# A change to a kernel

A Trainium2 kernel in raw Bass. Each change is traced through the code before it is run; then its result is given, and at the end why.

## The inputs

The reference program's inputs, by name, type and shape:

~~~text
x: float32 [3125, 128]
src: int32 [53125]
dst: int32 [53125]
edge_attr_128: float32 [53125, 128]
edge_weight: float32 [53125]
L0_gnn_weight: float32 [128, 128]
L1_gnn_u: float32 [1, 16]
L1_gnn_W1: float32 [272, 128]
L1_gnn_b1: float32 [128]
L1_gnn_g1: float32 [128]
L1_gnn_be1: float32 [128]
L1_gnn_W2: float32 [128, 128]
L1_gnn_b2: float32 [128]
L1_gnn_g2: float32 [128]
L1_gnn_be2: float32 [128]
L1_gnn_W3: float32 [128, 128]
L1_gnn_b3: float32 [128]
~~~

## The kernel

This version passes the check below. Parts that the changes do not touch are left out, as marked.

~~~python
from contextlib import ExitStack
import concourse.bass as bass
from concourse import mybir
F32 = mybir.dt.float32
I32 = mybir.dt.int32
F16 = mybir.dt.float16
ALU = mybir.AluOpType
ACT = mybir.ActivationFunctionType
AX = mybir.AxisListType
P = 128
N_NODES = 3125
N_EDGES = 53125
D = 128
D_U = 16
W = 125
TILES = N_NODES // W
J = 18
WIN = P * J
COLS = TILES * J
ROW = N_EDGES // W
SAMPLE = 25
NS = ROW // SAMPLE
B = TILES + 1
SLOTS = TILES + 1
PARTS = 2
W_SCALE = 4096.0
FIELDS = 2 + PARTS
GROUP = 4
BATCHES = -(-SLOTS // GROUP)
RING = 4
PAIR = 2
FIRST = 5
ON_ACT = 12
STAGES = 4
ROUND = 12582912.0
EPS = 1e-5
FJ = ROW // TILES
assert TILES * W == N_NODES and W * ROW == N_EDGES and FJ * TILES == ROW and NS * SAMPLE == ROW
def wait_count(engine, semaphore, count):
    if isinstance(count, int) and count <= 0:
        return
    engine.wait_ge(semaphore, count)
ARENA = RING * J * D + PAIR * (P * J // 2 + FIELDS * B * J // 2 + J * W) + ON_ACT * W
def gnn(nc, x, src, dst, edge_attr, edge_weight, w0, u, w1, b1, g1, be1, w2, b2, g2, be2, w3, b3, out):
    with ExitStack() as ctx:
        def sb(name, shape, dt=F32):
            return ctx.enter_context(nc.sbuf_tensor(name, shape, dt))
        def bank(name):
            return ctx.enter_context(nc.psum_tensor(name, [P, 512], F32))
        def sem(name):
            return ctx.enter_context(nc.semaphore(name))
# ... lines 52 to 60 left out
        before = sb("before", [P, P], F16)
        ident, ident16 = sb("ident", [P, P]), sb("ident16", [P, P], F16)
        dst_all = sb("dst_all", [W, ROW], I32)
        win_dst = sb("win_dst", [P, TILES, J], I32)
        win_src = sb("win_src", [P, TILES, J], I32)
        win_w = sb("win_w", [P, TILES, J])
        x_sb = sb("x_sb", [W, TILES, D])
        w0_sb, w1x_sb, w1a_sb, w2_sb, w3_sb = (sb(n, [D, D]) for n in ("w0_sb", "w1x_sb", "w1a_sb", "w2_sb", "w3_sb"))
        w1u_sb = sb("w1u_sb", [D_U + 1, D])
        u_col = sb("u_col", [D_U, 1])
        u_rep = sb("u_rep", [D_U + 1, W])
        b2_sb, b3_sb = sb("b2_sb", [1, D]), sb("b3_sb", [1, D])
        g1_sb, be1_sb, g2_sb, be2_sb = (sb(n, [D, 1]) for n in ("g1_sb", "be1_sb", "g2_sb", "be2_sb"))
# ... lines 74 to 82 left out
        dst_lo1 = sb("dst_lo1", [P, TILES, J])
# ... lines 84 to 90 left out
        def carve(parts, shape, dt=F32):
# ... lines 92 to 102 left out
            return flat
        attr = [carve(P, [J * D]) for _ in range(RING)]
        at_rank = [carve(P, [P, J], F16) for _ in range(PAIR)]
        values = [carve(P, [FIELDS, B * J], F16) for _ in range(PAIR)]
        at_node = [carve(P, [J, W]) for _ in range(PAIR)]
        distance = carve(P, [ON_ACT, W])
        assert (TILES - 1) % RING == 0
        taken[0] = J * D
        tgt1h, weighted = [None, None], [None, None]
        tgt1h[0], src1h = carve(P, [W, SLOTS], F16), carve(P, [W, SLOTS], F16)
        weighted[0] = [carve(P, [W, SLOTS], F16) for _ in range(PARTS)]
        assert taken[0] <= RING * J * D
        taken[0] = RING * J * D
        tgt1h[1] = carve(P, [W, SLOTS], F16)
        weighted[1] = [carve(P, [W, SLOTS], F16) for _ in range(PARTS)]
# ... lines 118 to 125 left out
        in_set = [sb(f"in_set{i}", [P, B, J], F16) for i in range(PAIR)]
        count = [sb(f"count{i}", [P, B, J], F16) for i in range(PAIR)]
        own_count = sb("own_count", [P, B, J], F16)
        records = sb("records", [P, TILES + 1, FIELDS, SLOTS], F16)
        agg1 = sb("agg1", [D, TILES, W])
        extra0 = sb("extra0", [P, TILES, D])
        x1_kept = extra0[0:W]
        lo1_now = [sb(f"lo1_now{i}", [P, J]) for i in range(PAIR)]
        cover = sb("cover", [P, 2])
        covered = sb("covered", [P, 2])
        flag_f = sb("flag_f", [1, 2])
        flag = sb("flag", [1, 1], I32)
        x_own = [sb(f"x_own{i}", [W, D]) for i in range(PAIR)]
        agg1_own = sb("agg1_own", [D, W])
        agg0_t = sb("agg0_t", [D, W])
        to_norm = sb("to_norm", [W, STAGES, D])
        normed = sb("normed", [W, STAGES - 1, D])
        turned = sb("turned", [D, STAGES - 1, W])
        result = [sb(f"result{i}", [W, D]) for i in range(PAIR)]
# ... lines 145 to 153 left out
        gen1_ps, gen0_ps = banks[4], banks[5]
        names = """iota ones before ident zeroed eps dst_in sampled below below_n start_sum start_f start bucket_end node_no
            x_in weights_in u_rep setup in_set count base own_count rank at_rank values at_node lo1_now distance at_node_act
            rec_mm agg1_mm records agg1 cover cover_sum flag_f flag
            tgt1h src1h weighted adj_mm adj agg_mm agg0 x_own agg1_own
            layer_mm relu sums stats mean_var std rstd normed turn_mm turned kept
            gen_turn gen_zeroed gen_in gen_x gen_dve gen_at gen_mm gen_step gen_done""".split()
        s = {n: sem(f"s_{n}") for n in names}
        s_out = [sem(f"s_out{i}") for i in range(PAIR)]
        s_window_in = [sem(f"s_window_in{i}") for i in range(2)]
        s_window_w_in = [sem(f"s_window_w_in{i}") for i in range(2)]
        s_attr_in = [sem(f"s_attr_in{i}") for i in range(RING)]
        x_by_tile = x.rearrange("(t w) f -> w t f", w=W)
        out_by_tile = out.rearrange("(t w) f -> t w f", w=W)
        n_weights = 14
        n_setup = 24
        def window(flat, at):
            return flat[bass.ds(at, WIN)].rearrange("(p j) -> p j", j=J)
        def cols(t, g):
            return t[:, bass.ds(g, 1), :].rearrange("p a j -> p (a j)")
        ORDER = [[0, 1, 2, 0, 1, 2, 0], [1, 2, 0, 1, 2, 0, 1]]
        def used_before(p, q):
            line = ORDER[p] + ORDER[1 - p] + ORDER[p][:q]
            return next(k for k in range(1, 2 * BATCHES) if line[-k] == ORDER[p][q])
        def slots_of(q):
            return range(q * GROUP, min((q + 1) * GROUP, SLOTS))
        def edge_windows(engine, step):
            for g in range(FIRST):
                step(g, g % RING)
            with engine.Fori(0, (TILES - FIRST) // RING) as turn:
                for k in range(FIRST, FIRST + RING):
                    step(turn * RING + k, k % RING)
        def tile_steps(engine, step):
            def at(b, p, low):
                step(b, p, low < TILES, max(0, low - TILES), min(low, STAGES))
            for b in range(STAGES):
                at(b, b % 2, b)
            with engine.Fori(STAGES // 2, TILES // 2) as pair:
                for p in range(2):
                    step(pair * 2 + p, p, True, 0, STAGES)
            for b in range(TILES - 1, TILES + STAGES):
                at(b, b % 2, b)
        def load_columns(engine, to, of, part, landed):
            low, high = ((0, FIRST), (FIRST, TILES))[part]
            with engine.Fori(low, high) as g:
                at = engine.value_load(start[0:1, bass.ds(g, 1)], min_val=0, max_val=N_EDGES - WIN)
                engine.dma_start(cols(to, g), window(of, at)).then_inc(landed[part], 16)
        block = ctx.enter_context(nc.Block())
        @block.gpsimd
        def _(pool):
            nc.gpsimd.iota(bucket_no[:], pattern=[[1, B], [0, J]], base=1, channel_multiplier=0,
                           allow_small_or_imprecise_dtypes=True).then_inc(s["iota"], 1)
            nc.gpsimd.iota(threshold[:], pattern=[[W, TILES]], base=0, channel_multiplier=0,
                           allow_small_or_imprecise_dtypes=True).then_inc(s["iota"], 1)
            nc.gpsimd.memset(ones[:], 1.0).then_inc(s["ones"], 1)
            nc.gpsimd.iota(window_no[:], pattern=[[1, TILES], [0, J]], base=0, channel_multiplier=0,
                           allow_small_or_imprecise_dtypes=True).then_inc(s["iota"], 1)
            nc.gpsimd.memset(second_half[:, :, 0:J // 2], 0.0).then_inc(s["iota"], 1)
            nc.gpsimd.iota(second_half[:, :, J // 2:J], pattern=[[-1, TILES], [0, J - J // 2]], base=TILES,
                           channel_multiplier=0, allow_small_or_imprecise_dtypes=True).then_inc(s["iota"], 1)
            nc.gpsimd.memset(scan_mask[:, :, 1:J], 1.0).then_inc(s["iota"], 1)
            nc.gpsimd.memset(scan_mask[:, :, 0:1], 0.0).then_inc(s["iota"], 1)
            nc.gpsimd.memset(before[:], 1.0).then_inc(s["before"], 1)
            pool.wait_ge(s["before"], 1)
            nc.gpsimd.affine_select(out=before[:], in_=before[:], compare_op=ALU.is_ge, fill=0.0, base=-1,
                                    pattern=[[1, P]], channel_multiplier=-1).then_inc(s["before"], 1)
            nc.gpsimd.memset(ident16[:], 0.0).then_inc(s["ident"], 1)
            pool.wait_ge(s["ident"], 1)
            nc.gpsimd.affine_select(out=ident16[:], in_=ident16[:], compare_op=ALU.not_equal, fill=1.0, base=0,
                                    pattern=[[-1, P]], channel_multiplier=1).then_inc(s["ident"], 1)
            pool.wait_ge(s["start"], 1)
            load_columns(pool, win_w, edge_weight, 0, s_window_w_in)
            nc.gpsimd.iota(rank_no[:], pattern=[[1, P], [0, J]], base=1, channel_multiplier=0,
                           allow_small_or_imprecise_dtypes=True).then_inc(s["iota"], 1)
            nc.gpsimd.iota(node_no_f[:], pattern=[[1, W]], base=1, channel_multiplier=0,
                           allow_small_or_imprecise_dtypes=True).then_inc(s["iota"], 1)
            load_columns(pool, win_w, edge_weight, 1, s_window_w_in)
            nc.gpsimd.iota(node_no[:], pattern=[[1, W], [0, SLOTS]], base=0, channel_multiplier=0,
                           allow_small_or_imprecise_dtypes=True).then_inc(s["node_no"], 1)
            nc.gpsimd.memset(ident[:], 0.0).then_inc(s["ident"], 1)
            pool.wait_ge(s["ident"], 3)
            nc.gpsimd.affine_select(out=ident[:], in_=ident[:], compare_op=ALU.not_equal, fill=1.0, base=0,
                                    pattern=[[-1, P]], channel_multiplier=1).then_inc(s["ident"], 1)
            nc.gpsimd.memset(extra0[:], 0.0).then_inc(s["zeroed"], 1)
            nc.gpsimd.memset(records[:, TILES, :, :], 0.0).then_inc(s["zeroed"], 1)
            nc.gpsimd.memset(eps[:], EPS).then_inc(s["eps"], 1)
            pool.wait_ge(s["flag"], 1)
            general = pool.value_load(flag[0:1, 0:1], min_val=0, max_val=P + 1)
            with pool.If(general > 0):
                with pool.Fori(0, TILES) as q:
                    pool.wait_ge(s["gen_in"], 64 * (q + 1))
                    pool.sem_inc(s["gen_turn"], 1)
                    for j in range(FJ):
                        nc.gpsimd.indirect_dma_start(
                            out=gen_x[:, j, :], out_offset=None, in_=x[:, :],
                            in_offset=bass.IndirectOffsetOnAxis(ap=gen_dst[:, j:j + 1], axis=0),
                        ).then_inc(s["gen_x"], 16)
                    pool.wait_ge(s["gen_step"], TILES * (q + 1))
        @block.sync
        def _(sp):
            sp.dma_start(dst_all[:], dst.rearrange("(p c) -> p c", c=ROW)).then_inc(s["dst_in"], 16)
            sp.wait_ge(s["start"], 1)
            def load_features(g, k):
                at = sp.value_load(start[0:1, bass.ds(g, 1)], min_val=0, max_val=N_EDGES - WIN)
                wait_count(sp, s["agg1_mm"], g - RING + 1)
                sp.dma_start(attr[k], edge_attr[bass.ds(at, WIN), :].rearrange("(p j) f -> p (j f)", j=J)) \
                  .then_inc(s_attr_in[k], 16)
            load_columns(sp, win_src, src, 0, s_window_in)
            for k in range(RING):
                load_features(k, k)
            load_columns(sp, win_src, src, 1, s_window_in)
            with sp.Fori(1, TILES // RING) as turn:
                for k in range(RING):
                    load_features(turn * RING + k, k)
            load_features(TILES - 1, 0)
            sp.wait_ge(s["flag"], 1)
            general = sp.value_load(flag[0:1, 0:1], min_val=0, max_val=P + 1)
            with sp.If(general > 0):
                with sp.Fori(0, TILES) as q:
                    for to, of in ((gen_src, src), (gen_dst, dst), (gen_w, edge_weight)):
                        sp.dma_start(to, of.rearrange("(p c) -> p c", c=ROW)[:, bass.ds(q * FJ, FJ)]) \
                          .then_inc(s["gen_in"], 16)
                    sp.dma_start(gen_attr, edge_attr.rearrange("(p c) f -> p c f", c=ROW)[:, bass.ds(q * FJ, FJ), :]) \
                      .then_inc(s["gen_in"], 16)
                    sp.wait_ge(s["gen_step"], TILES * (q + 1))
                    sp.sem_inc(s["gen_turn"], 1)
            def store(b, p, new, lo, hi):
                if hi == STAGES:
                    sp.wait_ge(s["normed"], b)
                    sp.dma_start(out_by_tile[bass.ds(b - STAGES, 1), :, :].rearrange("a w f -> (a w) f"),
                                 result[p][:]).then_inc(s_out[p], 16)
            tile_steps(sp, store)
            sp.wait_ge(s_out[0], 16 * (TILES - TILES // 2))
            sp.wait_ge(s_out[1], 16 * (TILES // 2))
        @block.scalar
        def _(act):
            act.wait_ge(s["start"], 1)
            load_columns(act, win_dst, dst, 0, s_window_in)
            load_columns(act, win_dst, dst, 1, s_window_in)
            act.dma_start(x_sb[:], x_by_tile).then_inc(s["x_in"], 16)
            for to, of in ((w0_sb[:], w0), (w1x_sb[:], w1[0:D, :]), (w1a_sb[:], w1[D:2 * D, :]), (w2_sb[:], w2),
                           (w3_sb[:], w3), (w1u_sb[0:D_U, :], w1[2 * D:2 * D + D_U, :]),
                           (w1u_sb[D_U:D_U + 1, :], b1.rearrange("(a n) -> a n", a=1)),
                           (u_col[:], u.rearrange("a n -> n a")),
                           (b2_sb[:], b2.rearrange("(a n) -> a n", a=1)), (b3_sb[:], b3.rearrange("(a n) -> a n", a=1)),
                           (g1_sb[:], g1.rearrange("(n a) -> n a", a=1)), (be1_sb[:], be1.rearrange("(n a) -> n a", a=1)),
                           (g2_sb[:], g2.rearrange("(n a) -> n a", a=1)), (be2_sb[:], be2.rearrange("(n a) -> n a", a=1))):
                act.dma_start(to, of).then_inc(s["weights_in"], 16)
            act.wait_ge(s["iota"], 9)
            act.wait_ge(s["ones"], 1)
            def keep(g, k):
                p = k % PAIR
                if isinstance(g, int) and g == 0:
                    act.wait_ge(s["setup"], n_setup)
                if isinstance(g, int) and g == FIRST - 1:
                    act.wait_ge(s["setup"], 2 * n_setup)
                wait_count(act, s["distance"], g - PAIR + 1)
                nc.scalar.activation(lo1_now[p][:], cols(dst_lo1, g), ACT.Copy).then_inc(s["lo1_now"], 1)
                act.wait_ge(s["lo1_now"], g + 1)
                wait_count(act, s["at_node_act"], g)
                for j in range(ON_ACT):
                    i = nc.scalar.activation(distance[:, j, :], node_no_f[:], ACT.Abs, scale=-1.0,
                                             bias=lo1_now[p][:, j:j + 1])
                i.then_inc(s["distance"], 1)
                act.wait_ge(s["distance"], g + 1)
                wait_count(act, s["agg1_mm"], g - PAIR + 1)
                nc.scalar.activation(at_node[p][:, 0:ON_ACT, :], distance[:], ACT.Relu, scale=-1.0,
                                     bias=ones[:, 0:1]).then_inc(s["at_node_act"], 1)
                if not (isinstance(g, int) and g == 0):
                    keep_sums(g - 1, 1 - p)
            def keep_sums(g, p):
                act.wait_ge(s["rec_mm"], g + 1)
                by_field = rec_ps[p][:, 0:FIELDS * B].rearrange("p (f b) -> p f b", b=B)
                nc.scalar.activation(
                    records[:, 0:TILES, :, bass.ds(g, 1)].rearrange("p t f a -> p f (t a)"),
                    by_field[:, :, 0:TILES], ACT.Copy).then_inc(s["records"], 1)
                nc.scalar.activation(
                    records[:, bass.ds(g, 1), :, TILES:SLOTS].rearrange("p a f c -> p (a f) c"),
                    by_field[:, :, TILES:B], ACT.Copy).then_inc(s["records"], 1)
                act.wait_ge(s["agg1_mm"], g + 1)
                nc.scalar.activation(cols(agg1, g), agg1_ps[p][:, 0:W], ACT.Copy).then_inc(s["agg1"], 1)
            edge_windows(act, keep)
            keep_sums(TILES - 1, (TILES - 1) % PAIR)
            act.wait_ge(s["flag"], 1)
            general = act.value_load(flag[0:1, 0:1], min_val=0, max_val=P + 1)
            with act.If(general > 0):
                act.wait_ge(s["gen_done"], 1)
            act.wait_ge(s["x_in"], 16)
            act.wait_ge(s["weights_in"], 16 * n_weights)
            act.wait_ge(s["eps"], 1)
            def tile(b, p, new, lo, hi):
                def keep_adj(q):
                    if not new:
                        return
                    k = ORDER[p][q]
                    n = len(slots_of(q)) * W
                    act.wait_ge(s["adj_mm"], BATCHES * b + q + 1)
                    if not isinstance(b, int) or BATCHES * b + q >= used_before(p, q):
                        act.wait_ge(s["agg_mm"], BATCHES * b + q - used_before(p, q) + 1)
                    nc.scalar.activation(adj[k][:, 0:n], adj_ps[k][0:W, 0:n], ACT.Copy).then_inc(s["adj"], 1)
                keep_adj(0)
                if new:
                    wait_count(act, s["agg_mm"], BATCHES * (b - 1))
                    nc.scalar.activation(x_own[p][:], x_sb[:, bass.ds(b, 1), :].rearrange("p a f -> p (a f)"),
                                         ACT.Copy).then_inc(s["x_own"], 1)
                if lo <= 1 < hi:
                    wait_count(act, s["layer_mm"], b - 1)
                    nc.scalar.activation(agg1_own[:], cols(agg1, b - 2), ACT.Copy).then_inc(s["agg1_own"], 1)
                keep_adj(1)
                if hi > 1:
# ... lines 364 to 379 left out
                if low < high:
                    act.wait_ge(s["layer_mm"], b)
                    wait_count(act, s["normed"], b - 1)
                    nc.scalar.activation(to_norm[:, low:high, :], hidden_ps[:, low - 1:high - 1, :], ACT.Relu).then_inc(s["relu"], 1)
                keep_adj(3)
                keep_adj(4)
# ... lines 386 to 392 left out
            tile_steps(act, tile)
        @block.vector
        def _(dve):
            dve.wait_ge(s["dst_in"], 16)
            nc.vector.tensor_copy(sampled[:], dst_all[:].rearrange("p (n s) -> p n s", s=SAMPLE)[:, :, 0]) \
              .then_inc(s["sampled"], 1)
            dve.wait_ge(s["sampled"], 1)
            dve.wait_ge(s["iota"], 2)
            nc.vector.tensor_tensor(below[:], sampled[:].unsqueeze(1).to_broadcast([W, TILES, NS]),
                                    threshold[:].unsqueeze(2).to_broadcast([W, TILES, NS]), ALU.is_lt) \
              .then_inc(s["below"], 1)
            dve.wait_ge(s["below"], 1)
            nc.vector.tensor_reduce(below_n[:], below[:], AX.X, ALU.add).then_inc(s["below_n"], 1)
            dve.wait_ge(s["start_sum"], 1)
            nc.vector.tensor_scalar(start_f[:], start_ps[0:1, 0:TILES], float(SAMPLE), -float(SAMPLE), ALU.mult, ALU.add) \
              .then_inc(s["start_f"], 1)
            dve.wait_ge(s["start_f"], 1)
            nc.vector.tensor_scalar(start[:], start_f[:], 0.0, float(N_EDGES - WIN), ALU.max, ALU.min) \
              .then_inc(s["start"], 1)
            TT, TS, STT = nc.vector.tensor_tensor, nc.vector.tensor_scalar, nc.vector.scalar_tensor_tensor
            def prepare(part, low, high):
                c, fc = slice(low, high), slice(low * J, high * J)
                flat = "p t j -> p (t j)"
                f = [field[:, k, fc].rearrange("p (t j) -> p t j", j=J) for k in range(FIELDS)]
                n = [n_setup * part]
                def done(instruction):
                    n[0] += 1
                    instruction.then_inc(s["setup"], 1)
                def ready():
                    dve.wait_ge(s["setup"], n[0])
                dve.wait_ge(s_window_in[part], 16 * 2 * (high - low))
                done(nc.vector.tensor_copy(dst_f[:, c], win_dst[:, c]))
                done(nc.vector.tensor_copy(src_f[:, c], win_src[:, c]))
                dve.wait_ge(s_window_w_in[part], 16 * (high - low))
                done(TS(w_scaled[:, c], win_w[:, c], W_SCALE, None, ALU.mult))
                ready()
                done(TS(dst_t[:, c], dst_f[:, c], -(W - 1) / 2, 1.0 / W, ALU.add, ALU.mult))
                done(TS(src_t[:, c], src_f[:, c], -(W - 1) / 2, 1.0 / W, ALU.add, ALU.mult))
                done(nc.vector.tensor_copy(f[2], w_scaled[:, c]))
                ready()
                done(TS(dst_t[:, c], dst_t[:, c], ROUND, -ROUND, ALU.add, ALU.add))
                done(TS(src_t[:, c], src_t[:, c], ROUND, -ROUND, ALU.add, ALU.add))
                done(TT(w_rest[:, c], w_scaled[:, c], f[2], ALU.subtract))
                ready()
                done(STT(dst_lo[:, c], dst_t[:, c], -float(W), dst_f[:, c], ALU.mult, ALU.add))
                done(STT(src_lo[:, c], src_t[:, c], -float(W), src_f[:, c], ALU.mult, ALU.add))
                done(TT(valid[:, c], dst_t[:, c], window_no[:, c], ALU.is_equal))
                done(TT(own_tile[:, c], src_t[:, c], window_no[:, c], ALU.is_equal))
                done(nc.vector.tensor_copy(f[3], w_rest[:, c]))
                ready()
                done(nc.vector.tensor_copy(f[0], src_lo[:, c]))
                done(nc.vector.tensor_copy(f[1], dst_lo[:, c]))
                done(STT(dst_lo1[:, c], dst_lo[:, c], 1.0, valid[:, c], ALU.add, ALU.mult))
                done(TT(shift[:, c], own_tile[:, c], second_half[:, c], ALU.mult))
                done(TT(exact[:, c], f[2], f[3], ALU.add))
                ready()
                done(TT(bucket_f[:, c], src_t[:, c], shift[:, c], ALU.add))
                done(TT(exact[:, c], exact[:, c], w_scaled[:, c], ALU.is_equal))
                ready()
                done(TT(exact[:, c], exact[:, c], valid[:, c], ALU.mult))
                ready()
                done(STT(bucket[:, c], bucket_f[:, c], 1.0, valid[:, c], ALU.add, ALU.mult))
                done(nc.vector.tensor_reduce(covered[:, part:part + 1], exact[:, c], AX.XY, ALU.add))
                ready()
                assert n[0] == n_setup * (part + 1)
            nc.vector.memset(bucket[:, TILES, :], 0.0).then_inc(s["bucket_end"], 1)
            dve.wait_ge(s["iota"], 5)
            prepare(0, 0, FIRST)
            def set_one_hot(g, p):
                wait_count(dve, s["values"], g - PAIR + 1)
                wait_count(dve, s["count"], g - PAIR + 1)
                TT(in_set[p][:], cols(bucket, g).unsqueeze(1).to_broadcast([P, B, J]), bucket_no[:], ALU.is_equal) \
                    .then_inc(s["in_set"], 1)
            def set_count(g, p):
                dve.wait_ge(s["in_set"], g + 1)
                wait_count(dve, s["base"], g - PAIR + 1)
                nc.vector.tensor_tensor_scan(
                    count[p][:].rearrange("p b j -> p (b j)"), scan_mask[:].rearrange("p b j -> p (b j)"),
                    in_set[p][:].rearrange("p b j -> p (b j)"), 0.0, ALU.mult, ALU.add).then_inc(s["count"], 1)
            dve.wait_ge(s["iota"], 9)
            dve.wait_ge(s["bucket_end"], 1)
            set_one_hot(0, 0)
            set_count(0, 0)
            def window_step(g, k):
                p = k % PAIR
                dve.wait_ge(s["base"], g + 1)
                wait_count(dve, s["rank"], g)
                TT(own_count[:], base_ps[p][:, 0:B * J].rearrange("p (b j) -> p b j", j=J), in_set[p][:], ALU.mult) \
                    .then_inc(s["own_count"], 1)
                if isinstance(g, int) and g == FIRST - 1:
                    prepare(1, FIRST, TILES)
                set_one_hot(g + 1, 1 - p)
                dve.wait_ge(s["own_count"], g + 1)
                rank = rank_all[:, bass.ds(g * J, J)]
                nc.vector.tensor_reduce(rank, own_count[:].rearrange("p b j -> p j b"), AX.X, ALU.max) \
                    .then_inc(s["rank"], 1)
                wait_count(dve, s["rec_mm"], g - PAIR + 1)
                TT(values[p].rearrange("p f (b j) -> p f b j", j=J),
                   in_set[p][:].unsqueeze(1).to_broadcast([P, FIELDS, B, J]),
                   field[:, :, bass.ds(g * J, J)].unsqueeze(2).to_broadcast([P, FIELDS, B, J]), ALU.mult) \
                    .then_inc(s["values"], 1)
                set_count(g + 1, 1 - p)
                dve.wait_ge(s["rank"], g + 1)
                TT(at_rank[p], rank.unsqueeze(1).to_broadcast([P, P, J]), rank_no[:], ALU.is_equal) \
                    .then_inc(s["at_rank"], 1)
                wait_count(dve, s["agg1_mm"], g - PAIR + 1)
                TT(at_node[p][:, ON_ACT:J, :], node_no_f[:].unsqueeze(1).to_broadcast([P, J - ON_ACT, W]),
                   cols(dst_lo1, g)[:, ON_ACT:J].unsqueeze(2).to_broadcast([P, J - ON_ACT, W]), ALU.is_equal) \
                    .then_inc(s["at_node"], 1)
            edge_windows(dve, window_step)
            def from_records(b, k):
                one = records[:, bass.ds(b, 1), k, :].rearrange("p a c -> p (a c)")
                return one.unsqueeze(1).to_broadcast([P, W, SLOTS])
            def target_one_hot(b, p):
                wait_count(dve, s["adj_mm"], BATCHES * (b - 1))
                TT(tgt1h[p], from_records(b, 1), node_no[:], ALU.is_equal).then_inc(s["tgt1h"], 1)
            def source_one_hot(b):
                wait_count(dve, s["weighted"], PARTS * b)
                TT(src1h, from_records(b, 0), node_no[:], ALU.is_equal).then_inc(s["src1h"], 1)
            def weigh(b, p, k):
                dve.wait_ge(s["src1h"], b + 1)
                wait_count(dve, s["adj_mm"], BATCHES * (b - 1))
                TT(weighted[p][k], src1h, from_records(b, 2 + k), ALU.mult).then_inc(s["weighted"], 1)
            dve.wait_ge(s["weights_in"], 16 * n_weights)
            nc.vector.memset(u_rep[:], 1.0).then_inc(s["u_rep"], 1)
            TT(cover[:, 0:1], covered[:, 0:1], covered[:, 1:2], ALU.add).then_inc(s["cover"], 1)
            dve.wait_ge(s["rank"], TILES)
            nc.vector.tensor_reduce(cover[:, 1:2], rank_all[:], AX.X, ALU.max).then_inc(s["cover"], 1)
            dve.wait_ge(s["u_rep"], 1)
            nc.vector.tensor_copy(u_rep[0:D_U, :], u_col[:].to_broadcast([D_U, W])).then_inc(s["u_rep"], 1)
            dve.wait_ge(s["cover"], 2)
            TS(cover[:, 1:2], cover[:, 1:2], float(P), None, ALU.is_gt).then_inc(s["cover"], 1)
            dve.wait_ge(s["records"], 2 * TILES)
            dve.wait_ge(s["agg1_mm"], TILES - 1)
            dve.wait_ge(s["node_no"], 1)
# ... lines 528 to 539 left out
            dve.wait_ge(s["weighted"], PARTS)
            TT(flag[:], flag_f[:, 0:1], flag_ps[0:1, 1:2], ALU.add).then_inc(s["flag"], 1)
            dve.wait_ge(s["flag"], 1)
            general = dve.value_load(flag[0:1, 0:1], min_val=0, max_val=P + 1)
            PREP, STEP = 3, 6
            with dve.If(general > 0):
                nc.vector.memset(records[:], 0.0).then_inc(s["gen_zeroed"], 1)
                nc.vector.memset(agg1[:], 0.0).then_inc(s["gen_zeroed"], 1)
                dve.wait_ge(s["gen_zeroed"], 2)
                with dve.Fori(0, TILES) as q:
                    at = q * (PREP + STEP * TILES)
                    dve.wait_ge(s["gen_in"], 64 * (q + 1))
                    dve.wait_ge(s["gen_x"], 16 * FJ * (q + 1))
                    TS(gen_dst_f, gen_dst, 1.0, None, ALU.add).then_inc(s["gen_dve"], 1)
                    TS(gen_src_f, gen_src, 1.0, None, ALU.add).then_inc(s["gen_dve"], 1)
                    TT(gen_x, gen_x, gen_w.unsqueeze(2).to_broadcast([W, FJ, D]), ALU.mult).then_inc(s["gen_dve"], 1)
                    with dve.Fori(0, TILES) as t:
                        dve.wait_ge(s["gen_dve"], at + PREP + STEP * t)
                        nodes = node_no_f[0:W, :].unsqueeze(1).to_broadcast([W, FJ, W])
                        TT(gen_at_dst, nodes, gen_dst_f.unsqueeze(2).to_broadcast([W, FJ, W]), ALU.is_equal) \
                            .then_inc(s["gen_dve"], 1)
                        TT(gen_at_src, nodes, gen_src_f.unsqueeze(2).to_broadcast([W, FJ, W]), ALU.is_equal) \
                            .then_inc(s["gen_dve"], 1)
                        dve.wait_ge(s["gen_dve"], at + PREP + STEP * t + 2)
                        TS(gen_dst_f, gen_dst_f, -float(W), None, ALU.add).then_inc(s["gen_dve"], 1)
                        TS(gen_src_f, gen_src_f, -float(W), None, ALU.add).then_inc(s["gen_dve"], 1)
                        dve.wait_ge(s["gen_mm"], q * TILES + t + 1)
                        TT(cols(agg1, t), cols(agg1, t), gen1_ps[:, 0:W], ALU.add).then_inc(s["gen_dve"], 1)
                        TT(cols(extra0, t)[:, 0:W], cols(extra0, t)[:, 0:W], gen0_ps[:, 0:W], ALU.add).then_inc(s["gen_dve"], 1)
                        dve.wait_ge(s["gen_dve"], at + PREP + STEP * t + STEP)
                        dve.sem_inc(s["gen_step"], 1)
                TT(tgt1h[0], from_records(0, 1), node_no[:], ALU.is_equal).then_inc(s["gen_zeroed"], 1)
                for k in range(PARTS):
                    nc.vector.memset(weighted[0][k], 0.0).then_inc(s["gen_zeroed"], 1)
                dve.wait_ge(s["gen_zeroed"], 3 + PARTS)
                dve.sem_inc(s["gen_done"], 1)
            dve.wait_ge(s["x_in"], 16)
            target_one_hot(1, 1)
            def tile(b, p, new, lo, hi):
# ... lines 579 to 587 left out
                if hi > lo:
# ... lines 589 to 597 left out
                    if lo == 0 or hi == STAGES:
                        i.then_inc(s["sums"], 1)
                        dve.wait_ge(s["sums"], b if lo == 0 else b)
                    for k in [k for k in (0, 3, 1, 2) if lo <= k < hi]:
                        if k == max(lo, 1) and k < 3:
# ... lines 603 to 615 left out
                if hi > lo:
                    dve.wait_ge(s["std"], b)
                    nc.vector.reciprocal(rstd[:, lo:hi], std[:, lo:hi]).then_inc(s["rstd"], 1)
                    dve.wait_ge(s["rstd"], b)
                    if hi > 1:
# ... lines 621 to 631 left out
        def _(pe):
            MM = nc.tensor.matmul
# ... lines 634 to 638 left out
            def count_ranks(g, p):
                pe.wait_ge(s["count"], g + 1)
                wait_count(pe, s["own_count"], g - PAIR + 1)
                to = base_ps[p][:, 0:B * J].rearrange("p (b j) -> p b j", j=J)
                MM(to, before[:], count[p][:, :, J - 1:J].to_broadcast([P, B, J]), start=True, stop=False)
                MM(to, ident16[:], count[p][:], start=False, stop=True).then_inc(s["base"], 1)
            count_ranks(0, 0)
            def window_step(g, k):
# ... lines 647 to 656 left out
                pe.wait_ge(s["at_node_act"], g + 1)
                pe.wait_ge(s_attr_in[k], 16 * (g // RING + 1) if isinstance(g, int) else 16 + 4 * (g - k))
                wait_count(pe, s["agg1"], g - PAIR + 1)
                for j in range(J):
# ... lines 661 to 663 left out
            edge_windows(pe, window_step)
            pe.wait_ge(s["cover"], 3)
            MM(flag_ps[:, 0:2], ones[:], cover[:], start=True, stop=True).then_inc(s["cover_sum"], 1)
            pe.wait_ge(s["flag"], 1)
            general = pe.value_load(flag[0:1, 0:1], min_val=0, max_val=P + 1)
            with pe.If(general > 0):
# ... lines 670 to 676 left out
                pe.wait_ge(s["gen_done"], 1)
            pe.wait_ge(s["x_in"], 16)
            pe.wait_ge(s["weights_in"], 16 * n_weights)
            pe.wait_ge(s["u_rep"], 2)
            pe.wait_ge(s["ident"], 4)
            def tile(b, p, new, lo, hi):
                def blocks(q):
                    k = ORDER[p][q]
                    if q == 0:
                        pe.wait_ge(s["tgt1h"], b + 1)
                        pe.wait_ge(s["weighted"], PARTS * (b + 1))
                    if not isinstance(b, int) or BATCHES * b + q >= used_before(p, q):
                        pe.wait_ge(s["adj"], BATCHES * b + q - used_before(p, q) + 1)
                    for c, slot in enumerate(slots_of(q)):
                        for part in range(PARTS):
                            i = MM(adj_ps[k][0:W, c * W:(c + 1) * W], tgt1h[p][:, :, slot],
                                   weighted[p][part][:, :, slot], start=(part == 0), stop=(part == PARTS - 1))
                    i.then_inc(s["adj_mm"], 1)
                def aggregate(t, p, q):
                    pe.wait_ge(s["adj"], BATCHES * t + q + 1)
                    if q == 0:
                        wait_count(pe, s["agg0"], t - 1)
                        pe.wait_ge(s["x_own"], t + 1)
                    for c, slot in enumerate(slots_of(q)):
                        rows = x_sb[:, slot, :] if slot < TILES else x_own[p][:]
                        i = MM(agg0_ps[p][:, 0:W], rows, adj[ORDER[p][q]][:, c * W:(c + 1) * W],
                               start=(slot == 0), stop=(slot == SLOTS - 1))
                    i.then_inc(s["agg_mm"], 1)
# ... lines 705 to 740 left out
_INS = ["x", "src", "dst", "edge_attr_128", "edge_weight", "L0_gnn_weight", "L1_gnn_u", "L1_gnn_W1", "L1_gnn_b1",
        "L1_gnn_g1", "L1_gnn_be1", "L1_gnn_W2", "L1_gnn_b2", "L1_gnn_g2", "L1_gnn_be2", "L1_gnn_W3", "L1_gnn_b3"]
def kernel(**inputs):
# ... lines 744 to 748 left out
    for name in _INS:
        a = np.ascontiguousarray(inputs[name])
        arrays[f"in_{name}"] = a
        args.append(nc.dram_tensor(f"in_{name}", a.shape, mybir.dt.from_np(a.dtype), kind="ExternalInput").ap())
    args.append(nc.dram_tensor("out_0", (N_NODES, D), F32, kind="ExternalOutput").ap())
# ... lines 754 to 756 left out
~~~

## The check

Each version is built for the chip and then run in the instruction-level simulator with its race detector on. The run must end, and the outputs must be finite and agree with the reference within bounds. A version can fail by a data race, a semaphore race, a deadlock, NaN or inf, wrong values, a read of memory that it has not written, or a refusal by the build. The simulator fills memory that was never written with NaN and refuses most reads of bytes that still belong to an earlier tile.

## Change 1, to the kernel above

~~~diff
--- before.py
+++ after.py
@@ -29,8 +29,9 @@
 BATCHES = -(-SLOTS // GROUP)
 RING = 4
 PAIR = 2
-FIRST = 5
-ON_ACT = 12
+PART_ENDS = [3, 9, 25]
+FIRST = PART_ENDS[1]
+ON_ACT = 11
 STAGES = 4
 ROUND = 12582912.0
 EPS = 1e-5
@@ -132,7 +133,7 @@
         x1_kept = extra0[0:W]
         lo1_now = [sb(f"lo1_now{i}", [P, J]) for i in range(PAIR)]
         cover = sb("cover", [P, 2])
-        covered = sb("covered", [P, 2])
+        covered = sb("covered", [P, len(PART_ENDS)])
         flag_f = sb("flag_f", [1, 2])
         flag = sb("flag", [1, 1], I32)
         x_own = [sb(f"x_own{i}", [W, D]) for i in range(PAIR)]
@@ -160,8 +161,8 @@
             gen_turn gen_zeroed gen_in gen_x gen_dve gen_at gen_mm gen_step gen_done""".split()
         s = {n: sem(f"s_{n}") for n in names}
         s_out = [sem(f"s_out{i}") for i in range(PAIR)]
-        s_window_in = [sem(f"s_window_in{i}") for i in range(2)]
-        s_window_w_in = [sem(f"s_window_w_in{i}") for i in range(2)]
+        s_window_in = [sem(f"s_window_in{i}") for i in range(len(PART_ENDS))]
+        s_window_in_pool = [sem(f"s_window_in_pool{i}") for i in range(len(PART_ENDS))]
         s_attr_in = [sem(f"s_attr_in{i}") for i in range(RING)]
         x_by_tile = x.rearrange("(t w) f -> w t f", w=W)
         out_by_tile = out.rearrange("(t w) f -> t w f", w=W)
@@ -193,11 +194,12 @@
                     step(pair * 2 + p, p, True, 0, STAGES)
             for b in range(TILES - 1, TILES + STAGES):
                 at(b, b % 2, b)
-        def load_columns(engine, to, of, part, landed):
-            low, high = ((0, FIRST), (FIRST, TILES))[part]
+        def part_of(part):
+            return ([0] + PART_ENDS)[part], PART_ENDS[part]
+        def load_columns(engine, to, of, low, high, landed):
             with engine.Fori(low, high) as g:
                 at = engine.value_load(start[0:1, bass.ds(g, 1)], min_val=0, max_val=N_EDGES - WIN)
-                engine.dma_start(cols(to, g), window(of, at)).then_inc(landed[part], 16)
+                engine.dma_start(cols(to, g), window(of, at)).then_inc(landed, 16)
         block = ctx.enter_context(nc.Block())
         @block.gpsimd
         def _(pool):
@@ -222,12 +224,14 @@
             nc.gpsimd.affine_select(out=ident16[:], in_=ident16[:], compare_op=ALU.not_equal, fill=1.0, base=0,
                                     pattern=[[-1, P]], channel_multiplier=1).then_inc(s["ident"], 1)
             pool.wait_ge(s["start"], 1)
-            load_columns(pool, win_w, edge_weight, 0, s_window_w_in)
+            load_columns(pool, win_w, edge_weight, *part_of(0), s_window_in_pool[0])
             nc.gpsimd.iota(rank_no[:], pattern=[[1, P], [0, J]], base=1, channel_multiplier=0,
                            allow_small_or_imprecise_dtypes=True).then_inc(s["iota"], 1)
             nc.gpsimd.iota(node_no_f[:], pattern=[[1, W]], base=1, channel_multiplier=0,
                            allow_small_or_imprecise_dtypes=True).then_inc(s["iota"], 1)
-            load_columns(pool, win_w, edge_weight, 1, s_window_w_in)
+            load_columns(pool, win_w, edge_weight, *part_of(1), s_window_in_pool[1])
+            for to, of in ((win_w, edge_weight), (win_dst, dst)):
+                load_columns(pool, to, of, *part_of(2), s_window_in_pool[2])
             nc.gpsimd.iota(node_no[:], pattern=[[1, W], [0, SLOTS]], base=0, channel_multiplier=0,
                            allow_small_or_imprecise_dtypes=True).then_inc(s["node_no"], 1)
             nc.gpsimd.memset(ident[:], 0.0).then_inc(s["ident"], 1)
@@ -258,11 +262,26 @@
                 wait_count(sp, s["agg1_mm"], g - RING + 1)
                 sp.dma_start(attr[k], edge_attr[bass.ds(at, WIN), :].rearrange("(p j) f -> p (j f)", j=J)) \
                   .then_inc(s_attr_in[k], 16)
-            load_columns(sp, win_src, src, 0, s_window_in)
+            load_columns(sp, win_src, src, *part_of(0), s_window_in[0])
             for k in range(RING):
                 load_features(k, k)
-            load_columns(sp, win_src, src, 1, s_window_in)
-            with sp.Fori(1, TILES // RING) as turn:
+            for to, of in ((win_src, src), (win_dst, dst)):
+                load_columns(sp, to, of, *part_of(1), s_window_in[1])
+            low, high = part_of(2)
+            for k in range(RING):
+                load_features(RING + k, k)
+                load_columns(sp, win_src, src, low + (high - low) // RING * k, low + (high - low) // RING * (k + 1),
+                             s_window_in[2])
+            sp.dma_start(x_sb[:], x_by_tile).then_inc(s["x_in"], 16)
+            for to, of in ((w0_sb[:], w0), (w1x_sb[:], w1[0:D, :]), (w1a_sb[:], w1[D:2 * D, :]), (w2_sb[:], w2),
+                           (w3_sb[:], w3), (w1u_sb[0:D_U, :], w1[2 * D:2 * D + D_U, :]),
+                           (w1u_sb[D_U:D_U + 1, :], b1.rearrange("(a n) -> a n", a=1)),
+                           (u_col[:], u.rearrange("a n -> n a")),
+                           (b2_sb[:], b2.rearrange("(a n) -> a n", a=1)), (b3_sb[:], b3.rearrange("(a n) -> a n", a=1)),
+                           (g1_sb[:], g1.rearrange("(n a) -> n a", a=1)), (be1_sb[:], be1.rearrange("(n a) -> n a", a=1)),
+                           (g2_sb[:], g2.rearrange("(n a) -> n a", a=1)), (be2_sb[:], be2.rearrange("(n a) -> n a", a=1))):
+                sp.dma_start(to, of).then_inc(s["weights_in"], 16)
+            with sp.Fori(2, TILES // RING) as turn:
                 for k in range(RING):
                     load_features(turn * RING + k, k)
             load_features(TILES - 1, 0)
@@ -288,25 +307,11 @@
         @block.scalar
         def _(act):
             act.wait_ge(s["start"], 1)
-            load_columns(act, win_dst, dst, 0, s_window_in)
-            load_columns(act, win_dst, dst, 1, s_window_in)
-            act.dma_start(x_sb[:], x_by_tile).then_inc(s["x_in"], 16)
-            for to, of in ((w0_sb[:], w0), (w1x_sb[:], w1[0:D, :]), (w1a_sb[:], w1[D:2 * D, :]), (w2_sb[:], w2),
-                           (w3_sb[:], w3), (w1u_sb[0:D_U, :], w1[2 * D:2 * D + D_U, :]),
-                           (w1u_sb[D_U:D_U + 1, :], b1.rearrange("(a n) -> a n", a=1)),
-                           (u_col[:], u.rearrange("a n -> n a")),
-                           (b2_sb[:], b2.rearrange("(a n) -> a n", a=1)), (b3_sb[:], b3.rearrange("(a n) -> a n", a=1)),
-                           (g1_sb[:], g1.rearrange("(n a) -> n a", a=1)), (be1_sb[:], be1.rearrange("(n a) -> n a", a=1)),
-                           (g2_sb[:], g2.rearrange("(n a) -> n a", a=1)), (be2_sb[:], be2.rearrange("(n a) -> n a", a=1))):
-                act.dma_start(to, of).then_inc(s["weights_in"], 16)
+            load_columns(act, win_dst, dst, *part_of(0), s_window_in[0])
             act.wait_ge(s["iota"], 9)
             act.wait_ge(s["ones"], 1)
             def keep(g, k):
                 p = k % PAIR
-                if isinstance(g, int) and g == 0:
-                    act.wait_ge(s["setup"], n_setup)
-                if isinstance(g, int) and g == FIRST - 1:
-                    act.wait_ge(s["setup"], 2 * n_setup)
                 wait_count(act, s["distance"], g - PAIR + 1)
                 nc.scalar.activation(lo1_now[p][:], cols(dst_lo1, g), ACT.Copy).then_inc(s["lo1_now"], 1)
                 act.wait_ge(s["lo1_now"], g + 1)
@@ -321,6 +326,8 @@
                                      bias=ones[:, 0:1]).then_inc(s["at_node_act"], 1)
                 if not (isinstance(g, int) and g == 0):
                     keep_sums(g - 1, 1 - p)
+                if isinstance(g, int) and g + 1 in PART_ENDS:
+                    act.wait_ge(s["setup"], n_setup * (PART_ENDS.index(g + 1) + 2))
             def keep_sums(g, p):
                 act.wait_ge(s["rec_mm"], g + 1)
                 by_field = rec_ps[p][:, 0:FIELDS * B].rearrange("p (f b) -> p f b", b=B)
@@ -332,6 +339,7 @@
                     by_field[:, :, TILES:B], ACT.Copy).then_inc(s["records"], 1)
                 act.wait_ge(s["agg1_mm"], g + 1)
                 nc.scalar.activation(cols(agg1, g), agg1_ps[p][:, 0:W], ACT.Copy).then_inc(s["agg1"], 1)
+            act.wait_ge(s["setup"], n_setup)
             edge_windows(act, keep)
             keep_sums(TILES - 1, (TILES - 1) % PAIR)
             act.wait_ge(s["flag"], 1)
@@ -410,7 +418,8 @@
             nc.vector.tensor_scalar(start[:], start_f[:], 0.0, float(N_EDGES - WIN), ALU.max, ALU.min) \
               .then_inc(s["start"], 1)
             TT, TS, STT = nc.vector.tensor_tensor, nc.vector.tensor_scalar, nc.vector.scalar_tensor_tensor
-            def prepare(part, low, high):
+            def prepare(part):
+                low, high = part_of(part)
                 c, fc = slice(low, high), slice(low * J, high * J)
                 flat = "p t j -> p (t j)"
                 f = [field[:, k, fc].rearrange("p (t j) -> p t j", j=J) for k in range(FIELDS)]
@@ -420,10 +429,11 @@
                     instruction.then_inc(s["setup"], 1)
                 def ready():
                     dve.wait_ge(s["setup"], n[0])
-                dve.wait_ge(s_window_in[part], 16 * 2 * (high - low))
+                n_pool = 2 if part == 2 else 1
+                dve.wait_ge(s_window_in[part], 16 * (3 - n_pool) * (high - low))
+                dve.wait_ge(s_window_in_pool[part], 16 * n_pool * (high - low))
                 done(nc.vector.tensor_copy(dst_f[:, c], win_dst[:, c]))
                 done(nc.vector.tensor_copy(src_f[:, c], win_src[:, c]))
-                dve.wait_ge(s_window_w_in[part], 16 * (high - low))
                 done(TS(w_scaled[:, c], win_w[:, c], W_SCALE, None, ALU.mult))
                 ready()
                 done(TS(dst_t[:, c], dst_f[:, c], -(W - 1) / 2, 1.0 / W, ALU.add, ALU.mult))
@@ -457,7 +467,7 @@
                 assert n[0] == n_setup * (part + 1)
             nc.vector.memset(bucket[:, TILES, :], 0.0).then_inc(s["bucket_end"], 1)
             dve.wait_ge(s["iota"], 5)
-            prepare(0, 0, FIRST)
+            prepare(0)
             def set_one_hot(g, p):
                 wait_count(dve, s["values"], g - PAIR + 1)
                 wait_count(dve, s["count"], g - PAIR + 1)
@@ -479,8 +489,8 @@
                 wait_count(dve, s["rank"], g)
                 TT(own_count[:], base_ps[p][:, 0:B * J].rearrange("p (b j) -> p b j", j=J), in_set[p][:], ALU.mult) \
                     .then_inc(s["own_count"], 1)
-                if isinstance(g, int) and g == FIRST - 1:
-                    prepare(1, FIRST, TILES)
+                if isinstance(g, int) and g + 1 in PART_ENDS:
+                    prepare(PART_ENDS.index(g + 1) + 1)
                 set_one_hot(g + 1, 1 - p)
                 dve.wait_ge(s["own_count"], g + 1)
                 rank = rank_all[:, bass.ds(g * J, J)]
@@ -515,7 +525,7 @@
                 TT(weighted[p][k], src1h, from_records(b, 2 + k), ALU.mult).then_inc(s["weighted"], 1)
             dve.wait_ge(s["weights_in"], 16 * n_weights)
             nc.vector.memset(u_rep[:], 1.0).then_inc(s["u_rep"], 1)
-            TT(cover[:, 0:1], covered[:, 0:1], covered[:, 1:2], ALU.add).then_inc(s["cover"], 1)
+            nc.vector.tensor_reduce(cover[:, 0:1], covered[:], AX.X, ALU.add).then_inc(s["cover"], 1)
             dve.wait_ge(s["rank"], TILES)
             nc.vector.tensor_reduce(cover[:, 1:2], rank_all[:], AX.X, ALU.max).then_inc(s["cover"], 1)
             dve.wait_ge(s["u_rep"], 1)
~~~

### Trace

1. Hunks in order.
 - Constants: `PART_ENDS = [3, 9, 25]`, `FIRST` 5→9, `ON_ACT` 12→11. These touch `distance`, `at_node`, `ARENA` and `edge_windows`.
 - `covered` becomes [P, 3].
 - There are three `s_window_in` and three `s_window_in_pool`; `s_window_w_in` is gone.
 - `load_columns` takes explicit low, high and semaphore.
 - Pool loads `win_w` for all parts and `win_dst` for part 2.
 - SP loads `win_src` for all parts, `win_dst` for part 1, then x and the 14 weights. Its feature loop starts at turn 2.
 - ACT loads only `win_dst` of part 0. Its setup waits move to before the loop and to the end of `keep`.
 - `prepare(part)` gets new counts and new call sites. A `tensor_reduce` over `covered` replaces the add.

2. Does every column of every window tensor get loaded once? The ranges are 0..2, 3..8 and 9..24.
 - `win_w`: pool part 0, part 1, and part 2 in the two-tensor loop.
 - `win_dst`: ACT part 0, SP part 1, pool part 2.
 - `win_src`: SP parts 0 and 1, then chunks of (25-9)//4 = 4 columns: 9-12, 13-16, 17-20, 21-24.
 All 25 columns of each are covered without overlap.

3. Do the wait totals match?
 - Part 0, `s_window_in[0]`: src 3 + dst 3 = 6 DMAs = 96; the wait is 16*2*3 = 96. Pool: 48 against 48.
 - Part 1: SP src 6 + dst 6 = 192; the wait is 16*2*6 = 192. Pool: 96 against 96.
 - Part 2: SP src 16 = 256; the wait is 16*1*16 = 256. Pool: 2*16*16 = 512 against 16*2*16 = 512.
 The Trainium skill's DMA page warns that an intermediate count says nothing about which bytes landed. Each wait here asks for the entire sum on a semaphore that belongs to one part, so no later DMA can fill in for an earlier one. The merged wait for `win_w` still precedes `TS(w_scaled...)`.

4. Feature ring. The first loop loads g=0..3, the second `load_features(RING + k, k)` gives 4..7, `Fori(2, 6)` gives 8..23, and the last gives 24 into slot 0. Waits before overwriting: g=4 needs `agg1_mm` 1, g=7 needs 4, g=8 needs 5. PE waits on `s_attr_in[k]`: static g=8, k=0 asks 16*3 = 48, which loads 0, 4 and 8 give. Dynamic g=9, k=1 asks 16+4*8 = 48 from 1, 5 and 9. At g=24, k=0 it asks 112, which is 7 loads (0, 4, ..., 24). These agree.

5. `edge_windows` with FIRST=9: static g=0..8 use slot g%4. The dynamic part has (25-9)//4 = 4 turns with k=9..12: slots 1, 2, 3, 0. The last is 3*4+12 = 24. Slot parity equals g parity (9→1, 10→0), so `p` alternates correctly across the boundary.

6. Can SP block `prepare`? Part 1 columns are issued before any ring wait, so `prepare(1)` at DVE step g=2 depends on no compute. Part 2 source chunks sit behind waits on `agg1_mm` 1, 2, 3 and 4. Those need windows 0..3, whose data are in parts 0 and 1 and features 0..3. `prepare(2)` runs at g=8. DVE reaches g=8 only with windows up to 7 progressing, which uses features up to 7, and feature 7 is issued immediately before the last chunk, behind only `agg1_mm` 4. Feature 8 waits on 5. No cycle arises there. The 15 x and weight DMAs have no wait.

7. Can the ACT wait at the end of `keep` deadlock? At g=2 it asks 24*(0+2) = 48, after `keep_sums(1, ...)`. DVE step 2 issues `own_count` after `base` 3, then `prepare(1)`, which waits only on DMAs and itself. `base` 3 comes from `count_ranks(2)`, whose printed waits are `count` 3 (DVE step 1) and `own_count` 1. PE's place for that call is left out. Any work of window 1 ahead of it needs `at_node_act` 2 and no `agg1`; work of window 2 needs `agg1` 1, which ACT gave in `keep(1)`. At g=8 the wait is 72; window 8 needs `agg1` 7, given by `keep_sums(6)` in `keep(7)`, and DVE's step 8 reaches `prepare(2)` with nothing from ACT's later steps. Closed as far as printed lines go.

8. Who orders reads of prepared columns? ACT `keep(0)` follows `act.wait_ge(s["setup"], n_setup)`; `keep(3)` follows 48; `keep(9)` follows 72. DVE `set_one_hot(3)` comes after `prepare(1)`, and `set_one_hot(9)` after `prepare(2)`. The last `ready()` waits for all 24 (3+3+3+5+5+2+1+2) of the part, so the same-engine read-after-write is guarded by a semaphore. `values` at g=2 reads `field` columns of part 0 while other columns were written; those are disjoint. The static test `g + 1 in PART_ENDS` fires at g=2 and g=8 only, since g=24 is dynamic; no `prepare(3)` occurs.

9. Does `ON_ACT = 11` leave a hole in `at_node`? ACT writes `0:ON_ACT` = 0..10 from a `distance` of 11 rows; DVE writes `ON_ACT:J` = 11..17, 7 rows with a broadcast of J-ON_ACT = 7. Together that is 18. ARENA shrinks by 125 words, as does the carve of `distance`: 2*(1152+936+2250)+1375 = 10051 past the ring. The printed second-phase carves need 3*1625 = 4875 there, and the first needs 2304+6500 = 8804 ≤ 9216. PE's wait for `at_node` is left out.

10. `covered`: columns 0, 1 and 2 are written by the three `prepare` calls, each followed by `ready()`, so all are written and visible before `tensor_reduce(cover[:, 0:1], covered[:], AX.X, ALU.add)`. It is a free-axis fp32 reduction on VectorE, which is legal, and the sums are small integers. Its `cover` increment still leads to waits on 2 and 3.

11. x and weights moved to SP: 14 DMAs increment `weights_in` to 224 and x gives `x_in` 16. ACT, DVE and PE all wait for both before use (`u_col` on DVE after `weights_in`). Is a write racing an earlier use? `x_sb` and the weight tensors are their own allocations and printed early phases do not read them.

12. Pool order: `iota` reaches 7 before the start wait, then 8 and 9 after part 0 loads. DVE needs 5 before `prepare(0)` and 9 afterwards; pool part 0 depends only on `start`. Pool does not wait on DVE during parts 1 and 2. `node_no` and `ident` come later but are waited for. Semaphores grow by two net.

13. The change balances. The riskiest new access is DVE reading part 2's `win_dst`, loaded by pool, and ACT reading `dst_lo1` column 9. These close with `dve.wait_ge(s_window_in_pool[part], 16 * n_pool * (high - low))` and the ACT wait for 72. Remaining doubt lies in omitted PE lines and in SP's extra static value loads. The forecast is a pass.

Verdict before the run: it passes the check (chance of passing: 88 in 100).

### Result

The version passed the check.

## Why change 1 passed

A near version read memory that it had not written, or went out of bounds:

~~~text
RuntimeError: Attempt to read data for sbuf tensor dst_lo1 (id: 49) accessed memory that's uninitialized
~~~

From that version to this one:

~~~diff
--- before.py
+++ after.py
@@ -313,6 +313,4 @@
             def keep(g, k):
                 p = k % PAIR
-                if isinstance(g, int) and g in [0] + PART_ENDS:
-                    act.wait_ge(s["setup"], n_setup * (([0] + PART_ENDS).index(g) + 1))
                 wait_count(act, s["distance"], g - PAIR + 1)
                 nc.scalar.activation(lo1_now[p][:], cols(dst_lo1, g), ACT.Copy).then_inc(s["lo1_now"], 1)
@@ -329,4 +327,6 @@
                 if not (isinstance(g, int) and g == 0):
                     keep_sums(g - 1, 1 - p)
+                if isinstance(g, int) and g + 1 in PART_ENDS:
+                    act.wait_ge(s["setup"], n_setup * (PART_ENDS.index(g + 1) + 2))
             def keep_sums(g, p):
                 act.wait_ge(s["rec_mm"], g + 1)
@@ -340,4 +340,5 @@
                 act.wait_ge(s["agg1_mm"], g + 1)
                 nc.scalar.activation(cols(agg1, g), agg1_ps[p][:, 0:W], ACT.Copy).then_inc(s["agg1"], 1)
+            act.wait_ge(s["setup"], n_setup)
             edge_windows(act, keep)
             keep_sums(TILES - 1, (TILES - 1) % PAIR)
~~~

ACT reads `cols(dst_lo1, g)` in `keep`, and DVE writes those columns in three `prepare` calls. The third part starts at window 9. With `FIRST = PART_ENDS[1]`, `edge_windows` unrolls windows 0 to 8 and emits 9 to 24 inside `Fori`, where `g` is not a Python int.

The near version put its wait at the head of `keep` under `isinstance(g, int) and g in [0] + PART_ENDS`. That emits 24 at window 0 and 48 at window 3, but nothing at window 9. ACT could therefore read column 9 before `prepare(2)` had written it. The message names uninitialized `dst_lo1` but no window; column 9 or a later one is likely.

This version tests `g + 1 in PART_ENDS` at the end of `keep`. It waits for 48 after window 2 and for 24*(1+2) = 72 after window 8, the last unrolled one, so the loop starts with part 2 prepared. `act.wait_ge(s["setup"], n_setup)` before `edge_windows` covers window 0. The old kernel likewise waited for its second part at `g == FIRST - 1`, an unrolled window.

The rule comes from the code: a Python test of the form `isinstance(g, int) and ...` emits nothing for a loop's register value. The message confirms the result of losing the wait.

The trace in hindsight. The forecast was right. Step 8 decided it: ACT's `keep(9)` follows 72, and step 5 had fixed that window 9 is the first dynamic one. Step 13 named `dst_lo1` column 9 as a riskiest access, which matches the tensor in the message. Step 7 rested on PE lines left out of `window_step`, and step 9 left PE's wait for `at_node` open. The pass settles both for the simulated run only: no deadlock at the 48 and 72 waits, and no race from the 11 and 7 split of `at_node`. Step 13's doubt about value loads is settled as to the build.

To carry over. When a wait is emitted by a Python test on a window number and the unrolled prefix is followed by a hardware loop, check that the window carrying each wait is an unrolled one, above all where a part begins exactly at the loop's first window.
